# Pacing the Pool queue's indirect scatters into the two slot tables

A Trainium2 kernel in raw Bass, reviewed for correctness before it was run.

## The reference

~~~python
import numpy as np
import jax
import jax.numpy as jnp
def _softmax(x, axis=-1):
    return jax.nn.softmax(x, axis=axis)
def _gelu(x):
    return jax.nn.gelu(x, approximate=True)
def _silu(x):
    return jax.nn.silu(x)
def _sigmoid(x):
    return jax.nn.sigmoid(x)
def _layernorm(x, axis=-1, eps=1e-05):
    m = jnp.mean(x, axis=axis, keepdims=True)
    v = jnp.var(x, axis=axis, keepdims=True)
    return (x - m) / jnp.sqrt(v + eps)
def _scatter_add(tgt, idx, src, axis=0):
    return tgt.at[idx].add(src)
def _segment_sum(src, seg, n):
    return jax.ops.segment_sum(src, seg, n)
kernel_name = 'mk_gnn_preln_d2_gnn_r32_56fd28'
def setup_inputs(seed: int=0):
    np.random.seed(seed)
    _w = jnp.asarray
    def _rec_inputs():
        import jax
        import jax.numpy as jnp
        _gk = jax.random.key(seed)
        x = -0.0003713 + 1 * jax.random.normal(jax.random.fold_in(_gk, 1), (50000, 256), jnp.float32)
        _s = jax.random.randint(jax.random.fold_in(_gk, 2), (12500,), 0, 50000, jnp.int32)
        _d = jax.random.randint(jax.random.fold_in(_gk, 3), (12500,), 0, 50000, jnp.int32)
        _loop = jnp.arange(50000, dtype=jnp.int32)
        src = jnp.concatenate([_s, _d, _loop])
        dst = jnp.concatenate([_d, _s, _loop])
        _o = jnp.argsort(dst, stable=True)
        src = src[_o]
        dst = dst[_o]
        return (x, src, dst)
    x, src, dst = _rec_inputs()
    def _L0_gnn_setup():
        import jax, jax.numpy as jnp
        import numpy as np
        N_NODES = 50000
        N_EDGES = 25000
        D_IN = 256
        D_OUT = 256
        BN_EPS = 1e-05
        def _forward(x, edge_index, w1, b1, gamma, beta, w2, b2, w_gcn, b_gcn):
            n = x.shape[0]
            h = x @ w1.T + b1
            mean = jnp.mean(h, axis=0)
            var = jnp.var(h, axis=0)
            h = (h - mean) * jax.lax.rsqrt(var + BN_EPS) * gamma + beta
            h = jax.nn.relu(h)
            h = h @ w2.T + b2
            xw = h @ w_gcn.T
            src = jnp.concatenate([edge_index[0], jnp.arange(n, dtype=edge_index.dtype)])
            dst = jnp.concatenate([edge_index[1], jnp.arange(n, dtype=edge_index.dtype)])
            deg = jax.ops.segment_sum(jnp.ones_like(dst, dtype=xw.dtype), dst, num_segments=n)
            dinv = jnp.where(deg > 0, jax.lax.rsqrt(jnp.maximum(deg, 1.0)), 0.0)
            norm = dinv[src] * dinv[dst]
            msgs = xw[src] * norm[:, None]
            out = jax.ops.segment_sum(msgs, dst, num_segments=n) + b_gcn
            return out
        key = jax.random.key(seed)
        ks = jax.random.split(key, 8)
        x = jax.random.normal(ks[0], (N_NODES, D_IN), dtype=jnp.float32)
        edge_index = jax.random.randint(ks[1], (2, N_EDGES), 0, N_NODES, dtype=jnp.int64)
        s1 = 1.0 / np.sqrt(D_IN)
        s2 = 1.0 / np.sqrt(D_OUT)
        w1 = jax.random.uniform(ks[2], (D_OUT, D_IN), jnp.float32, -s1, s1)
        b1 = jax.random.uniform(ks[3], (D_OUT,), jnp.float32, -s1, s1)
        gamma = jnp.ones((D_OUT,), jnp.float32)
        beta = jnp.zeros((D_OUT,), jnp.float32)
        w2 = jax.random.uniform(ks[4], (D_OUT, D_OUT), jnp.float32, -s2, s2)
        b2 = jax.random.uniform(ks[5], (D_OUT,), jnp.float32, -s2, s2)
        w_gcn = jax.random.uniform(ks[6], (D_OUT, D_OUT), jnp.float32, -s2, s2)
        b_gcn = jnp.zeros((D_OUT,), jnp.float32)
        return {'x': x, 'edge_index': edge_index, 'w1': w1, 'b1': b1, 'gamma': gamma, 'beta': beta, 'w2': w2, 'b2': b2, 'w_gcn': w_gcn, 'b_gcn': b_gcn}
    _L0_gnn_all = _L0_gnn_setup()
    _L0_gnn_in = {k: v for k, v in _L0_gnn_all.items() if k in ('w1', 'b1', 'gamma', 'beta', 'w2', 'b2', 'w_gcn', 'b_gcn')}
    del _L0_gnn_all
    def _L1_gnn_setup():
        import jax, jax.numpy as jnp
        import numpy as np
        N = 50000
        E = 50000
        D = 256
        H = 8
        DH = D // H
        key = jax.random.key(seed)
        ks = jax.random.split(key, 12)
        s = 1.0 / np.sqrt(D)
        inp = {'x': jax.random.normal(ks[0], (N, D), dtype=jnp.float32), 'row': jax.random.randint(ks[1], (E,), 0, N), 'col': jax.random.randint(ks[2], (E,), 0, N), 'Wq': jax.random.normal(ks[3], (D, D), dtype=jnp.float32) * s, 'bq': jax.random.normal(ks[4], (D,), dtype=jnp.float32) * s, 'Wk': jax.random.normal(ks[5], (D, D), dtype=jnp.float32) * s, 'bk': jax.random.normal(ks[6], (D,), dtype=jnp.float32) * s, 'Wv': jax.random.normal(ks[7], (D, D), dtype=jnp.float32) * s, 'bv': jax.random.normal(ks[8], (D,), dtype=jnp.float32) * s, 'Wo': jax.random.normal(ks[9], (D, D), dtype=jnp.float32) * s, 'bo': jax.random.normal(ks[10], (D,), dtype=jnp.float32) * s}
        return inp
    _L1_gnn_all = _L1_gnn_setup()
    _L1_gnn_in = {k: v for k, v in _L1_gnn_all.items() if k in ('Wq', 'bq', 'Wk', 'bk', 'Wv', 'bv', 'Wo', 'bo')}
    del _L1_gnn_all
    return {'x': x, 'src': src, 'dst': dst, 'L0_gnn_w1': _L0_gnn_in['w1'], 'L0_gnn_b1': _L0_gnn_in['b1'], 'L0_gnn_gamma': _L0_gnn_in['gamma'], 'L0_gnn_beta': _L0_gnn_in['beta'], 'L0_gnn_w2': _L0_gnn_in['w2'], 'L0_gnn_b2': _L0_gnn_in['b2'], 'L0_gnn_w_gcn': _L0_gnn_in['w_gcn'], 'L0_gnn_b_gcn': _L0_gnn_in['b_gcn'], 'L1_gnn_Wq': _L1_gnn_in['Wq'], 'L1_gnn_bq': _L1_gnn_in['bq'], 'L1_gnn_Wk': _L1_gnn_in['Wk'], 'L1_gnn_bk': _L1_gnn_in['bk'], 'L1_gnn_Wv': _L1_gnn_in['Wv'], 'L1_gnn_bv': _L1_gnn_in['bv'], 'L1_gnn_Wo': _L1_gnn_in['Wo'], 'L1_gnn_bo': _L1_gnn_in['bo']}
def reference(x, src, dst, L0_gnn_w1, L0_gnn_b1, L0_gnn_gamma, L0_gnn_beta, L0_gnn_w2, L0_gnn_b2, L0_gnn_w_gcn, L0_gnn_b_gcn, L1_gnn_Wq, L1_gnn_bq, L1_gnn_Wk, L1_gnn_bk, L1_gnn_Wv, L1_gnn_bv, L1_gnn_Wo, L1_gnn_bo):
    import jax
    import jax.numpy as jnp
    def _L0_gnn_ref(x, edge_index, w1, b1, gamma, beta, w2, b2, w_gcn, b_gcn):
        import jax, jax.numpy as jnp
        import numpy as np
        N_NODES = 50000
        N_EDGES = 25000
        D_IN = 256
        D_OUT = 256
        BN_EPS = 1e-05
        def _forward(x, edge_index, w1, b1, gamma, beta, w2, b2, w_gcn, b_gcn):
            n = x.shape[0]
            h = x @ w1.T + b1
            mean = jnp.mean(h, axis=0)
            var = jnp.var(h, axis=0)
            h = (h - mean) * jax.lax.rsqrt(var + BN_EPS) * gamma + beta
            h = jax.nn.relu(h)
            h = h @ w2.T + b2
            xw = h @ w_gcn.T
            src = jnp.concatenate([edge_index[0], jnp.arange(n, dtype=edge_index.dtype)])
            dst = jnp.concatenate([edge_index[1], jnp.arange(n, dtype=edge_index.dtype)])
            deg = jax.ops.segment_sum(jnp.ones_like(dst, dtype=xw.dtype), dst, num_segments=n)
            dinv = jnp.where(deg > 0, jax.lax.rsqrt(jnp.maximum(deg, 1.0)), 0.0)
            norm = dinv[src] * dinv[dst]
            msgs = xw[src] * norm[:, None]
            out = jax.ops.segment_sum(msgs, dst, num_segments=n) + b_gcn
            return out
        return _forward(x, edge_index, w1, b1, gamma, beta, w2, b2, w_gcn, b_gcn)
    def _L1_gnn_ref(x, row, col, Wq, bq, Wk, bk, Wv, bv, Wo, bo):
        import jax, jax.numpy as jnp
        import numpy as np
        N = 50000
        E = 50000
        D = 256
        H = 8
        DH = D // H
        n = x.shape[0]
        scaling = DH ** (-0.5)
        q = (x @ Wq + bq).reshape(n, DH, H) * scaling
        k = (x @ Wk + bk).reshape(n, DH, H)
        v = (x @ Wv + bv).reshape(n, DH, H)
        s = jnp.einsum('edh,edh->eh', q[row], k[col])
        m = jax.ops.segment_max(s, row, num_segments=n)
        e = jnp.exp(s - m[row])
        z = jax.ops.segment_sum(e, row, num_segments=n)
        a = e / z[row]
        out = jax.ops.segment_sum(a[:, None, :] * v[col], row, num_segments=n)
        return out.reshape(n, -1) @ Wo + bo
    edge_index = jnp.stack([src, dst])
    h = jnp.maximum(_layernorm(x, axis=-1), 0.0)
    x = x + _L0_gnn_ref(h, edge_index, L0_gnn_w1, L0_gnn_b1, L0_gnn_gamma, L0_gnn_beta, L0_gnn_w2, L0_gnn_b2, L0_gnn_w_gcn, L0_gnn_b_gcn)
    h = jnp.maximum(_layernorm(x, axis=-1), 0.0)
    x = x + _L1_gnn_ref(h, src, dst, L1_gnn_Wq, L1_gnn_bq, L1_gnn_Wk, L1_gnn_bk, L1_gnn_Wv, L1_gnn_bv, L1_gnn_Wo, L1_gnn_bo)
    return x
_drawn_inputs = setup_inputs
def setup_inputs(seed=0):
    import zlib
    import numpy as np
    out = dict(_drawn_inputs(seed))
    spreads = {'L0_gnn_gamma': (1.0, 0.2), 'L0_gnn_beta': (0.0, 0.366), 'L0_gnn_b_gcn': (0.0, 0.1)}
    factors = {'L0_gnn_b1': 8.0, 'L0_gnn_b2': 2.724, 'L1_gnn_bq': 8.0, 'L1_gnn_bk': 8.0}
    for name, (base, spread) in spreads.items():
        noise = np.random.default_rng([zlib.crc32(name.encode()), seed]).standard_normal(out[name].shape)
        drawn = base * np.exp(spread * noise) if base else spread * noise
        out[name] = jnp.asarray(drawn.astype(out[name].dtype))
    for name, factor in factors.items():
        out[name] = (out[name] * factor).astype(out[name].dtype)
    return out
~~~

## The kernel before

This version passed the check below.

Parts that the change does not touch are left out, as marked.

~~~python
from contextlib import ExitStack
import concourse.bass as bass
from concourse import mybir
F32 = mybir.dt.float32
BF16 = mybir.dt.bfloat16
F16 = mybir.dt.float16
I32 = mybir.dt.int32
ALU = mybir.AluOpType
ACT = mybir.ActivationFunctionType
AX = mybir.AxisListType
P = 128
D = 256
KC = D // P
H = 8
DH = D // H
ROWS = 4
TILE = P * ROWS
SLOTS = 8
CLASSES = 8
BODY = 6
TAKEN = 16
LAYERS = 8
RING = 6
SHORT = 3
FAR = 1 << 17
NONE = -3.0e38
SCALE = float(DH) ** -0.5
LOW = -1.0e30
EPS = 1e-5
HIST = 6
PEAKS, WEIGHTS = 0, H
STATE = 2 * H
# ... lines 33 to 101 left out
def over_columns(eng, turns, lag, step):
    assert lag < SLOTS
    def turn(i, first, after):
        for k in range(SLOTS if not after else lag):
            def at(l):
                back, slot = divmod(k - l, SLOTS)
                if (first and back < 0) or (after and back == 0):
                    return None
# ... lines 110 to 128 left out
def build(nc, x, src, dst, w1, b1, gamma, beta, w2, b2, w_gcn, b_gcn,
          wq, bq, wk, bk, wv, bv, wo, bo, out):
    plan = Plan(x.shape[0], src.shape[0])
    NT, TAB, COLS, WIDTH = plan.tiles, plan.table, plan.cols, plan.wide
    FOUND = (plan.most_takes + plan.most_beside) * TAKEN
    SLOT_WORDS = P * plan.subtiles
    def dram(name, shape, dt=F32):
        return nc.dram_tensor(name, shape, dt, kind="Internal").ap()
# ... lines 137 to 146 left out
    with ExitStack() as ctx:
        def sb(name, shape, dt=F32, where=ctx):
            return where.enter_context(nc.sbuf_tensor(name, shape, dt))
        in_use = []
        def sem(name):
            in_use.append(nc.alloc_semaphore(name))
            return in_use[-1]
        def pool_dma_sem(name):
            return nc.alloc_semaphore(name)
        def end_part():
# ... lines 157 to 161 left out
            for s in in_use:
                nc.release_semaphore(s)
# ... lines 164 to 210 left out
        held = nc.alloc_semaphore("held")
# ... lines 212 to 215 left out
        with ExitStack() as part:
# ... lines 217 to 237 left out
            ps = [part.enter_context(nc.psum_tensor(f"prep_ps{i}", [P, 512], F32)) for i in range(4)]
# ... lines 239 to 250 left out
            vchain = sem("prep_vector_chain")
            best = sb("edge_best", [P, SLOTS], where=part)
            best_ready = sem("edge_best_ready")
            replaced = sem("edge_replaced")
# ... lines 255 to 257 left out
            class_ps = part.enter_context(nc.psum_tensor("class_ps", [P, 512], F32))
# ... lines 259 to 280 left out
            with nc.Block() as block:
# ... lines 282 to 380 left out
                def _(dve):
# ... lines 382 to 433 left out
                    with dve.Fori(0, takes) as i:
                        for h in range(2):
                            v.max(out=best[:, :], in_=words[:, :]).then_inc(best_ready, 1)
                            hold(dve, best_ready, i * 2 + (h + 1))
                            v.tensor_copy(found[:, bass.ds(i * TAKEN + h * SLOTS, SLOTS)], best[:, :].bitcast(I32))
                            v.match_replace(out=words[:, :], in_to_replace=best[:, :], in_values=words[:, :],
                                            imm_value=NONE).then_inc(replaced, 1)
# ... lines 441 to 506 left out
                        if third < 2:
                            link(v.tensor_tensor(b_rest[:, third, :], left, b_thirds[:, third, :], ALU.subtract))
                            left = b_rest[:, third, :]
                    link(v.tensor_scalar(b_out[:, :], b_thirds[:, 0, :], ident[:, 0:1], None, ALU.mult))
                    for third in (1, 2):
                        link(v.scalar_tensor_tensor(b_out[:, :], b_thirds[:, third, :], ident[:, third:third + 1], b_out[:, :], ALU.mult, ALU.add))
                    dve.wait_ge(w_peaks_ready, 1)
                    link(v.tensor_scalar(unscale[:, :], w_peaks[:, :], 2.0 ** -100, 2.0 ** -13, ALU.max, ALU.mult))
                    link(v.reciprocal(w_scale[:, :], unscale[:, :]))
                    link(v.tensor_scalar(w_flat, w_flat, w_scale[:, 0:1], None, ALU.mult))
                    by_head = w_qkv[:, :, :].rearrange("p k (n d h) -> p (k n) h d", n=3, h=H)
                    hi = w_qkv_hi[:, :, :].rearrange("p k (n h d) -> p (k n) h d", n=3, h=H)
                    lo = w_qkv_lo[:, :, :].rearrange("p k (n h d) -> p (k n) h d", n=3, h=H)
                    link(v.tensor_copy(b_qkv[:, :].rearrange("p (n h d) -> p n h d", n=3, h=H),
                                       b_raw[:, :].rearrange("p (n d h) -> p n h d", n=3, h=H)))
                    link(v.tensor_copy(hi, by_head))
                    link(v.tensor_tensor(lo, by_head, hi, ALU.subtract))
        end_part()
        with ExitStack() as part:
            two = range(2)
            xb = [sb(f"a_x{u}", [P, ROWS, D], where=part) for u in two]
            stats = [sb(f"a_stats{u}", [P, ROWS, 6], where=part) for u in two]
            moments = [sb(f"a_moments{u}", [P, ROWS, 2], where=part) for u in two]
            std = [sb(f"a_std{u}", [P, ROWS], where=part) for u in two]
            rstd = [sb(f"a_rstd{u}", [P, ROWS], where=part) for u in two]
            shift = [sb(f"a_shift{u}", [P, ROWS], where=part) for u in two]
            hn = [sb(f"a_hn{u}", [P, ROWS, D], where=part) for u in two]
            ht = [sb(f"a_ht{u}", [P, KC, TILE], where=part) for u in two]
            h1 = [sb(f"h1_{u}", [P, KC, TILE], where=part) for u in two]
            zero = sb("zero", [P, 2 * D], where=part)
            third = HIST // 2
            hot_hi = [sb(f"hot_hi{w}", [P, third, NT * ROWS], F16, where=part) for w in two]
            hot_lo = [sb(f"hot_lo{w}", [P, third, 2, P], F16, where=part) for w in two]
            bn_stats = sb("bn_stats", [P, KC, NT * 6], where=part)
            bn_moments = sb("bn_moments", [P, KC, 2], where=part)
            bn_scale = sb("bn_scale", [P, KC], where=part)
            bn_shift = sb("bn_shift", [P, KC], where=part)
            x_loaded = [sem(f"a_x_loaded{u}") for u in two]
            stats_ready = [sem(f"a_stats_ready{u}") for u in two]
            moments_ready = [sem(f"a_moments_ready{u}") for u in two]
            std_ready = [sem(f"a_std_ready{u}") for u in two]
            rstd_ready = [sem(f"a_rstd_ready{u}") for u in two]
            shift_ready = [sem(f"a_shift_ready{u}") for u in two]
            hn_ready = [sem(f"a_hn_ready{u}") for u in two]
            turned = [sem(f"a_turned{u}") for u in two]
            ht_ready = [sem(f"a_ht_ready{u}") for u in two]
            product_ready = [sem(f"a_product_ready{u}") for u in two]
            h1_ready = [sem(f"a_h1_ready{u}") for u in two]
            h1_counted = [sem(f"a_h1_counted{u}") for u in two]
            h1_stored = [sem(f"a_h1_stored{u}") for u in two]
            hot_ready = [sem(f"hot_ready{w}") for w in two]
            hot_used = [sem(f"hot_used{w}") for w in two]
            zeroed = pool_dma_sem("tables_zeroed")
            dst_put = pool_dma_sem("dst_put")
            zero_ready = sem("zero_ready")
            with ExitStack() as inner, nc.Block() as block:
                hist_ps = [inner.enter_context(nc.psum_tensor(f"hist_ps{i}", [P, NT * ROWS], F32)) for i in two]
                turn_ps = [inner.enter_context(nc.psum_tensor(f"a_turn_ps{u}", [P, KC * TILE], F32)) for u in two]
                h1_ps = inner.enter_context(nc.psum_tensor("a_h1_ps", [P, KC * TILE], F32))
                @block.sync
                def _(sp):
                    def step(at):
                        if (here := at(0)) is None:
                            return
                        i, u = here
                        tile = i * 2 + u
                        if not isinstance(i, int) or i > 0:
                            sp.wait_ge(hn_ready[u], i)
                        if isinstance(tile, int) and tile == NT - 1:
                            rows = x[tile * TILE:plan.n, :].rearrange("(p r) d -> p (r d)", r=ROWS)
                            sp.dma_start(xb[u][0:plan.last_p, :, :].rearrange("p r d -> p (r d)"), rows).then_inc(x_loaded[u], 16)
                        else:
                            sp.dma_start(xb[u][:, :, :].rearrange("p r d -> p (r d)"), row_block(x, tile)).then_inc(x_loaded[u], 16)
                    over_tiles(sp, plan, 0, step)
                @block.gpsimd
                def _(pool):
                    pool.memset(zero[:, :], 0.0).then_inc(zero_ready, 1)
                    pool.wait_ge(zero_ready, 1)
                    for table in (src_slots, dst_slots):
                        pool.dma_start(table.rearrange("(p s) o -> p (s o)", p=P), zero[:, 0:plan.subtiles].bitcast(I32)).then_inc(zeroed, 16)
                    for table, width in ((state_table, STATE), (agg_table, D)):
                        pool.dma_start(table[TAB:TAB + 2 * P, :].rearrange("(p r) d -> p r d", p=P),
                                       zero[:, 0:2 * width].rearrange("p (r d) -> p r d", r=2)).then_inc(zeroed, 16)
                    pool.wait_ge(zeroed, 64)
                    for k in range(WIDTH):
                        nc.gpsimd.indirect_dma_start(out=dst_slots, out_offset=bass.IndirectOffsetOnAxis(ap=dst_goal[:, k:k + 1], axis=0),
                                                     in_=dst_word[:, k:k + 1], in_offset=None,
                                                     bounds_check=SLOT_WORDS - 1, oob_is_err=False).then_inc(dst_put, 16)
                    pool.wait_ge(dst_put, 16 * WIDTH)
                @block.scalar
                def _(act):
                    def step(at):
                        if at(4) is not None:
                            i, u = at(4)
                            act.wait_ge(h1_ready[u], i + 1)
                            act.dma_start(h1_table[bass.ds((i * 2 + u) * P, P), :], h1[u][:, :, :].rearrange("p k c -> p (k c)")).then_inc(h1_stored[u], 16)
                        if at(3) is not None:
                            i, u = at(3)
                            act.wait_ge(product_ready[u], i + 1)
                            act.wait_ge(h1_stored[u], 16 * i)
                            act.wait_ge(h1_counted[u], i)
                            for oc in range(KC):
                                last = nc.scalar.activation(h1[u][:, oc, :], h1_ps[:, oc * TILE:(oc + 1) * TILE],
                                                            ACT.Identity, bias=bn_in[:, 0, oc:oc + 1])
                            last.then_inc(h1_ready[u], 1)
                        if at(1) is not None:
                            i, u = at(1)
                            act.wait_ge(turned[u], i + 1)
                            act.wait_ge(product_ready[u], i)
                            for kc in range(KC):
                                last = nc.scalar.activation(ht[u][:, kc, :], turn_ps[u][:, kc * TILE:(kc + 1) * TILE], ACT.Copy)
                            last.then_inc(ht_ready[u], 1)
                        if at(0) is not None:
                            i, u = at(0)
                            act.wait_ge(moments_ready[u], i + 1)
                            act.wait_ge(shift_ready[u], i)
                            nc.scalar.activation(std[u][:, :], moments[u][:, :, 1], ACT.Sqrt, bias=eps_col[:, 0:1]).then_inc(std_ready[u], 1)
                            act.wait_ge(shift_ready[u], i + 1)
                            act.wait_ge(turned[u], i)
                            for j in range(ROWS):
                                last = nc.scalar.activation(hn[u][:, j, :], xb[u][:, j, :], ACT.Relu,
                                                            bias=shift[u][:, j:j + 1], scale=rstd[u][:, j:j + 1])
                            last.then_inc(hn_ready[u], 1)
                    over_tiles(act, plan, 4, step)
                    for u in two:
                        act.wait_ge(h1_stored[u], 16 * (NT // 2))
                @block.tensor
                def _(pe):
                    def step(at):
                        if at(1) is not None:
                            i, u = at(1)
                            tile = i * 2 + u
                            fixed = isinstance(tile, int)
                            for w in two:
                                pe.wait_ge(hot_ready[w], tile + 1)
                                for c in range(third):
                                    first = fixed and tile == 0 and w == 0 and c == 0
                                    end = fixed and tile == NT - 1 and w == 1 and c == third - 1
                                    for b in two:
                                        last = nc.tensor.matmul(hist_ps[b][:, :], hot_lo[w][:, c, b, :], hot_hi[w][:, c, :],
                                                                start=first, stop=end)
                                last.then_inc(hot_used[w], 1)
                            pe.wait_ge(hn_ready[u], i + 1)
                            pe.wait_ge(ht_ready[u], i)
                            for kc in range(KC):
                                for j in range(ROWS):
                                    last = nc.tensor.transpose(turn_ps[u][:, kc * TILE + j * P:kc * TILE + (j + 1) * P],
                                                               hn[u][:, j, kc * P:(kc + 1) * P], ident[:, :])
                            last.then_inc(turned[u], 1)
                        if at(2) is not None:
                            i, u = at(2)
                            pe.wait_ge(ht_ready[u], i + 1)
                            pe.wait_ge(h1_ready[1 - u], i + u)
                            for oc in range(KC):
                                for kc in range(KC):
                                    last = nc.tensor.matmul(h1_ps[:, oc * TILE:(oc + 1) * TILE], w1_t[:, kc, oc * P:(oc + 1) * P],
                                                            ht[u][:, kc, :], start=kc == 0, stop=kc == KC - 1)
                            last.then_inc(product_ready[u], 1)
                    over_tiles(pe, plan, 2, step)
                @block.vector
                def _(dve):
                    v = nc.vector
                    def one_hots(tile, w):
                        hold(dve, hot_used[w], tile)
                        for c in range(third):
                            col = bass.ds(tile * HIST + (w * third + c), 1)
                            v.tensor_scalar(hot_hi[w][:, c, :], lane[:, 0:NT * ROWS], dst_hi[:, col], None, ALU.is_equal)
                        last = v.tensor_tensor(hot_lo[w][:, :, :, :].rearrange("p c b q -> p (c b) q"),
                                               lane[:, 0:P].unsqueeze(1).to_broadcast([P, 2 * third, P]),
                                               lo_pair[:, bass.ds(tile * HIST + w * third, third), :].rearrange("p c b -> p (c b)")
                                               .unsqueeze(2).to_broadcast([P, 2 * third, P]), ALU.is_equal)
# ... lines 678 to 724 left out
            HOTS = 8
            ints = sb("sort_ints", [P, 3, SLOTS], I32, where=part)
            fields = [sb(f"sort_fields{h}", [P, 3, SLOTS], where=part) for h in halves]
            subtile = [sb(f"sort_subtile{h}", [P, SLOTS], where=part) for h in halves]
            hot = [sb(f"sort_hot{k}", [P, subtiles], F16, where=part) for k in range(HOTS)]
            lane_hot = [sb(f"sort_lane_hot{k}", [P, P], F16, where=part) for k in range(HOTS)]
            base = sb("sort_base", [P, subtiles], F16, where=part)
            chosen = [sb(f"sort_chosen{h}", [P, subtiles], where=part) for h in halves]
            rank = [sb(f"sort_rank{h}", [P, SLOTS], where=part) for h in halves]
            address = [sb(f"sort_address{h}", [P, SLOTS], where=part) for h in halves]
            outside = [sb(f"sort_outside{h}", [P, SLOTS], where=part) for h in halves]
            src_goal = sb("src_goal", [P, FOUND], I32, where=part)
            staged_goal = [sb(f"staged_goal{h}", [P, SLOTS], I32, where=part) for h in halves]
            staged_word = [sb(f"staged_word{h}", [P, SLOTS], I32, where=part) for h in halves]
            roots = sb("roots", [P, subtiles], where=part)
            root_t = sb("root_t", [P, 4, P], where=part)
# ... lines 741 to 755 left out
            src_goals_ready = sem("src_goals_ready")
            src_put = [pool_dma_sem(f"src_put{h}") for h in halves]
            slots_written = sem("slots_written")
            slots_loaded = sem("slots_loaded")
# ... lines 760 to 778 left out
            with ExitStack() as inner, nc.Block() as block:
                mix_ps = [inner.enter_context(nc.psum_tensor(f"mix_ps{u}", [P, ROWS * D], F32)) for u in two]
                prefix = [inner.enter_context(nc.psum_tensor(f"sort_prefix{h}", [P, 512], F32)) for h in halves]
                total = inner.enter_context(nc.psum_tensor("sort_total", [P, 512], F32))
                degree = inner.enter_context(nc.psum_tensor("sort_degree", [P, 512], F32))
# ... lines 784 to 906 left out
                def _(dve):
# ... lines 908 to 932 left out
                    def sort_take(i, h):
                        n = i * 2 + (h + 1)
                        w = found[:, bass.ds(i * TAKEN + h * SLOTS, SLOTS)]
                        v.tensor_scalar(ints[:, 0, :], w, 22, 0x1FE, ALU.logical_shift_right, ALU.bitwise_and)
                        v.tensor_scalar(ints[:, 1, :], w, 31, None, ALU.logical_shift_right)
# ... lines 938 to 943 left out
                    def sort_hot(i, m):
                        h, k = divmod(m, SLOTS)
                        wait_past(dve, placed, i * TAKEN + (m + 1 - HOTS))
                        v.tensor_scalar(hot[m % HOTS][:, :], lane[:, 0:subtiles], subtile[h][:, k:k + 1], None, ALU.is_equal)
# ... lines 948 to 952 left out
                    def sort_rank(i, m):
                        h, k = divmod(m, SLOTS)
                        hold_past(dve, rank_ready, i * TAKEN + (m - 1))
                        dve.wait_ge(prefix_ready, i * TAKEN + (m + 1))
                        v.scalar_tensor_tensor(chosen[m % 2][:, :], prefix[m % 2][:, 0:subtiles], 1.0, hot[m % HOTS][:, :], ALU.mult, ALU.mult,
                                               accum_out=rank[h][:, k:k + 1]).then_inc(rank_ready, 1)
                        if k == SLOTS - 1:
                            n = i * 2 + (h + 1)
                            hold(dve, rank_ready, i * TAKEN + (m + 1))
                            v.tensor_scalar(outside[h][:, :], subtile[h][:, :], float(subtiles), float(1 << 20), ALU.is_ge, ALU.mult)
                            v.scalar_tensor_tensor(address[h][:, :], rank[h][:, :], float(subtiles), subtile[h][:, :],
                                                   ALU.mult, ALU.add).then_inc(address_ready, 1)
                            dve.wait_ge(address_ready, n)
                            v.tensor_tensor(src_goal[:, bass.ds(i * TAKEN + h * SLOTS, SLOTS)], address[h][:, :], outside[h][:, :], ALU.add).then_inc(src_goals_ready, 1)
                    def sort_columns(i, m, count):
                        for m in range(m, m + count):
                            if m % SLOTS == 0:
                                sort_take(i, m // SLOTS)
                            sort_hot(i, m)
                            for back, work in ((1, sort_base), (2, sort_rank)):
                                turn, at = (i, m - back) if m >= back else (i + -1, m - back + TAKEN)
                                if isinstance(turn, int) and turn < 0:
                                    continue
                                if work is sort_base and at % 4 < 3:
                                    continue
                                work(turn, at)
                    def body(b, with_sort):
                        m = 0
                        for t in range(BODY):
                            if not isinstance(b, int) or b * BODY + t > 0:
                                back, u = divmod(t - 1, 2)
                                mix_tile(b * (BODY // 2) + back, u)
                            if with_sort:
                                sort_columns(b, m, chunk[t])
                                m += chunk[t]
                    body(0, True)
                    with dve.Fori(1, beside) as b:
                        body(b, True)
                    with dve.Fori(beside, plan.bodies) as b:
                        body(b, False)
                    for t in range(plan.bodies * BODY - 1, NT):
                        mix_tile(t // 2, t % 2)
                    with dve.Fori(0, after) as s:
                        sort_columns(s + beside, 0, TAKEN)
                    end = takes + -1
                    sort_base(end, TAKEN - 1)
                    for m in (TAKEN - 2, TAKEN - 1):
                        sort_rank(end, m)
                    done = [0]
                    def chain(ins):
                        done[0] += 1
                        ins.then_inc(tables, 1)
                        dve.wait_ge(tables, done[0])
                    hold(dve, base_ready, takes * 4)
                    hold(dve, placed, takes * TAKEN + 1)
                    v.reduce_max(over[:, 0:1], base[:, :], axis=AX.X)
                    chain(v.reduce_max(over[:, 1:2], degree[:, 0:subtiles], axis=AX.X))
                    v.tensor_scalar(over[:, 0:1], over[:, 0:1], float(P), None, ALU.is_gt)
                    chain(v.tensor_scalar(over[:, 1:2], over[:, 1:2], float(LAYERS), None, ALU.is_gt))
                    v.tensor_copy(both[:, 1:2], dst_over[:, :])
                    v.tensor_tensor(both[:, 0:1], over[:, 0:1], over[:, 1:2], ALU.max).then_inc(over_ready, 1)
                    dve.wait_ge(over_summed, 1)
                    v.tensor_scalar(slow[:, :], total[:, 0:1], 1.0, None, ALU.min)
                    chain(v.tensor_scalar(unsorted[:, :], total[:, 1:2], 1.0, None, ALU.min))
                    v.tensor_scalar(over[:, 0:1], slow[:, :], -1.0, 1.0, ALU.mult, ALU.add)
                    chain(v.tensor_scalar(over[:, 1:2], unsorted[:, :], -1.0, 1.0, ALU.mult, ALU.add))
                    v.tensor_scalar(over[:, 2:3], all_cols[:, :], slow[:, 0:1], 1.0, ALU.mult, ALU.max)
                    v.tensor_scalar(over[:, 3:4], all_cols[:, :], unsorted[:, 0:1], 1.0, ALU.mult, ALU.max)
                    chain(v.tensor_scalar(own_degree[:, :], degree[:, 0:subtiles], over[:, 0:1], None, ALU.mult))
                    v.tensor_copy(slow_cols[:, :], over[:, 2:3])
                    v.tensor_scalar(slow_tiles[:, :], slow[:, :], float(NT - 1), 1.0, ALU.mult, ALU.add)
                    v.tensor_copy(sum_cols[:, :], over[:, 3:4])
                    v.tensor_scalar(neg_one[:, :], over[:, 1:2], -1.0, None, ALU.mult)
                    for l in range(LAYERS):
                        v.tensor_scalar(absent[:, :, l], own_degree[:, :], float(l), LOW, ALU.is_le, ALU.mult)
                    dve.wait_ge(slots_loaded, 32)
                    v.tensor_scalar(slots_i[:, 0, :, :], slots[:, :, :], 16, None, ALU.logical_shift_right)
                    chain(v.tensor_scalar(slots_i[:, 1, :, :], slots[:, :, :], 0xFFFF, None, ALU.bitwise_and))
                    chain(v.tensor_copy(slots_f[:, :, :, :], slots_i[:, :, :, :]))
                    v.tensor_scalar(slot_lane[:, :], slots_f[:, 0, 0, :], over[:, 0:1], -float(P), ALU.mult, ALU.add)
                    v.tensor_scalar(sum_lane[:, :], slots_f[:, 0, 1, :], neg_one[:, 0:1], float(P), ALU.mult, ALU.add)
                    v.tensor_scalar(vacant[:, 0, :], slots_f[:, 0, 0, :], float(P), slow[:, 0:1], ALU.is_lt, ALU.max)
                    chain(v.tensor_scalar(vacant[:, 1, :], slots_f[:, 0, 1, :], float(P), unsorted[:, 0:1], ALU.is_lt, ALU.max))
                    v.scalar_tensor_tensor(slot_node[:, :], vacant[:, 0, :], float(FAR), slots_f[:, 1, 0, :], ALU.mult, ALU.add)
                    v.scalar_tensor_tensor(sum_node[:, :], vacant[:, 1, :], float(FAR), slots_f[:, 1, 1, :], ALU.mult, ALU.add)
                @block.gpsimd
                def _(pool):
                    beside, after, takes = load_takes(pool)
                    def put_by_src(i, h):
                        hold(pool, src_goals_ready, i * 2 + (h + 1))
                        hold_past(pool, src_put[h], i * 16 * SLOTS)
                        at = bass.ds(i * TAKEN + h * SLOTS, SLOTS)
                        pool.tensor_copy(staged_goal[h][:, :], src_goal[:, at])
                        pool.tensor_copy(staged_word[h][:, :], src_word[:, at]).then_inc(src_staged, 1)
                        hold(pool, src_staged, i * 2 + (h + 1))
                        for k in range(SLOTS):
                            nc.gpsimd.indirect_dma_start(out=src_slots, out_offset=bass.IndirectOffsetOnAxis(ap=staged_goal[h][:, k:k + 1], axis=0),
                                                         in_=staged_word[h][:, k:k + 1], in_offset=None,
                                                         bounds_check=SLOT_WORDS - 1, oob_is_err=False).then_inc(src_put[h], 16)
                    for h in halves:
                        put_by_src(0, h)
                    with pool.Fori(1, takes) as i:
                        for h in halves:
                            put_by_src(i, h)
                    for h in halves:
                        hold(pool, src_put[h], takes * 16 * SLOTS)
                    pool.sem_inc(slots_written, 1)
        end_part()
        def wait_past(eng, s, value):
            if not isinstance(value, int) or value > 0:
                eng.wait_ge(s, value)
        def gather(rows, table, index):
            return nc.gpsimd.indirect_dma_start(out=rows, out_offset=None, in_=table,
                                                in_offset=bass.IndirectOffsetOnAxis(ap=index, axis=0))
        def scatter(table, index, rows, **how):
            return nc.gpsimd.indirect_dma_start(out=table, out_offset=bass.IndirectOffsetOnAxis(ap=index, axis=0),
                                                in_=rows, in_offset=None, **how)
        subtiles = NT * ROWS
        with ExitStack() as part, nc.Block() as block:
            word = sb("sum_word", [P, 1], I32, where=part)
            ints = sb("sum_ints", [P, 4], I32, where=part)
            parts = sb("sum_parts", [P, 4], where=part)
            place = sb("sum_place", [P, 1], where=part)
            odd_i = sb("sum_odd_i", [P, 1], I32, where=part)
            odd = sb("sum_odd", [P, 1], where=part)
            live = sb("sum_live", [P, 1], where=part)
            node = sb("sum_from", [P, 1], where=part)
            key = sb("sum_key", [P, 1], where=part)
            apart = sb("sum_apart", [P, 1], where=part)
            from_i = sb("sum_from_i", [P, 1], I32, where=part)
            goal = sb("sum_goal", [P, 1], I32, where=part)
            same = sb("sum_same", [P, P], where=part)
            rank_of = sb("sum_rank_of", [P, P], where=part)
            rank = sb("sum_rank", [P, 1], where=part)
            got = sb("sum_got", [P, D], where=part)
            summed = sb("sum_summed", [P, D], where=part)
            across = part.enter_context(nc.psum_tensor("sum_across", [P, 512], F32))
            sum_ps = part.enter_context(nc.psum_tensor("sum_ps", [P, 512], F32))
            column_free = sem("sum_column_free")
            decoding = sem("sum_decoding")
            staged = sem("sum_staged")
            across_ready = sem("sum_across_ready")
            ranked = sem("sum_ranked")
            goal_ready = sem("sum_goal_ready")
            gathered = pool_dma_sem("sum_gathered")
            scattered = pool_dma_sem("sum_scattered")
            sum_ready = sem("sum_sum_ready")
            summed_ready = sem("sum_summed_ready")
            def load_columns(eng):
                return eng.value_load(sum_cols[0:1, 0:1], min_val=1, max_val=FOUND)
            @block.gpsimd
            def _(pool):
                columns = load_columns(pool)
                pool.sem_inc(column_free, 1)
                with pool.Fori(0, columns) as n:
                    hold(pool, staged, n + 1)
                    gather(got[:, :], y_table, from_i[:, 0:1]).then_inc(gathered, 16)
                    hold(pool, summed_ready, n + 1)
                    hold(pool, goal_ready, n + 1)
                    scatter(agg_table, goal[:, 0:1], summed[:, :], compute_op=ALU.add).then_inc(scattered, 16)
                    hold(pool, scattered, n * 16 + 16)
                    pool.sem_inc(column_free, 1)
            @block.vector
            def _(dve):
                columns = load_columns(dve)
                v = nc.vector
                with dve.Fori(0, columns) as n:
                    steps = 8
                    done = [0]
                    def link(ins):
                        done[0] += 1
                        ins.then_inc(decoding, 1)
                        dve.wait_ge(decoding, n * steps + done[0])
                    hold(dve, column_free, n + 1)
                    link(v.tensor_copy(word[:, :], found[:, bass.ds(n, 1)]))
                    v.tensor_scalar(ints[:, 0:1], word[:, :], 22, 0x1FE, ALU.logical_shift_right, ALU.bitwise_and)
                    v.tensor_scalar(ints[:, 1:2], word[:, :], 31, None, ALU.logical_shift_right)
                    v.tensor_scalar(ints[:, 2:3], word[:, :], 14, 0x1FC, ALU.logical_shift_right, ALU.bitwise_and)
                    link(v.tensor_scalar(ints[:, 3:4], word[:, :], 0xFFFF, None, ALU.bitwise_and))
                    link(v.tensor_copy(parts[:, :], ints[:, :]))
                    link(v.tensor_scalar(place[:, :], parts[:, 0:1], 0.5, -1.0, ALU.mult, ALU.add))
                    v.tensor_scalar(live[:, :], place[:, :], 250.0, unsorted[:, 0:1], ALU.is_lt, ALU.mult)
# ... lines 1135 to 1169 left out
        with ExitStack() as part, nc.Block() as block:
# ... lines 1171 to 1223 left out
            turn_ps = part.enter_context(nc.psum_tensor("c_turn_ps", [P, KC * TILE], F32))
            sum_ps = part.enter_context(nc.psum_tensor("c_sum_ps", [P, ROWS * D], F32))
            qkv_ps = [part.enter_context(nc.psum_tensor(f"c_qkv_ps{i}", [P, ROWS * D], F32)) for i in range(2)]
# ... lines 1227 to 1461 left out
        with ExitStack() as part, nc.Block() as block:
# ... lines 1463 to 1497 left out
            across = part.enter_context(nc.psum_tensor("slow_across", [P, 512], F32))
            sum_ps = part.enter_context(nc.psum_tensor("slow_sum_ps", [P, 512], F32))
            spread_ps = part.enter_context(nc.psum_tensor("slow_spread_ps", [P, H * P], F32))
# ... lines 1501 to 1655 left out
        with ExitStack() as part, nc.Block() as block:
            HEADS = ROWS * H
# ... lines 1658 to 1683 left out
            turn_ps = part.enter_context(nc.psum_tensor("e_turn_ps", [P, ROWS, 2 * P], F16))
            prefix_ps = part.enter_context(nc.psum_tensor("e_prefix_ps", [P, ROWS, P], F32))
            q_ps = [part.enter_context(nc.psum_tensor(f"e_q_ps{b}", [P, 2, D], F32)) for b in two]
            small_ps = part.enter_context(nc.psum_tensor("e_small_ps", [P, 512], F32))
            mean_ps = [part.enter_context(nc.psum_tensor(f"e_mean_ps{kc}", [P, TILE], F32)) for kc in range(KC)]
            out_ps = part.enter_context(nc.psum_tensor("e_out_ps", [P, 2, D], F32))
# ... lines 1690 to 1982 left out
INPUTS = ["x", "src", "dst"] + ["L0_gnn_" + k for k in ("w1", "b1", "gamma", "beta", "w2", "b2", "w_gcn", "b_gcn")] + \
    ["L1_gnn_" + k for k in ("Wq", "bq", "Wk", "bk", "Wv", "bv", "Wo", "bo")]
def kernel(**inputs):
# ... lines 1986 to 1990 left out
    for name in INPUTS:
        a = np.ascontiguousarray(inputs[name])
        arrays[f"in_{name}"] = a
        args.append(nc.dram_tensor(f"in_{name}", a.shape, mybir.dt.from_np(a.dtype), kind="ExternalInput").ap())
    out = nc.dram_tensor("out", list(arrays["in_x"].shape), F32, kind="ExternalOutput").ap()
# ... lines 1996 to 1998 left out
~~~

## The change

The edge words are placed in `dst_slots` and `src_slots` by many [128, 1] indirect scatters issued back to back from the Pool queue. The change keeps the number of outstanding scatters small: before scatter `k` is issued, Pool waits until the count on the scatter semaphore shows `k - 1` of the earlier ones done, so about two are in flight at a time. The destination table paces itself on `dst_put`, the source table on `src_put[h]` of its half. The closing waits for the full counts stay as they were.

~~~diff
--- before.py
+++ after.py
@@ -588,8 +588,10 @@
                         pool.dma_start(table[TAB:TAB + 2 * P, :].rearrange("(p r) d -> p r d", p=P),
                                        zero[:, 0:2 * width].rearrange("p (r d) -> p r d", r=2)).then_inc(zeroed, 16)
                     pool.wait_ge(zeroed, 64)
                     for k in range(WIDTH):
+                        if k > 1:
+                            pool.wait_ge(dst_put, 16 * (k - 1))
                         nc.gpsimd.indirect_dma_start(out=dst_slots, out_offset=bass.IndirectOffsetOnAxis(ap=dst_goal[:, k:k + 1], axis=0),
                                                      in_=dst_word[:, k:k + 1], in_offset=None,
                                                      bounds_check=SLOT_WORDS - 1, oob_is_err=False).then_inc(dst_put, 16)
                     pool.wait_ge(dst_put, 16 * WIDTH)
@@ -1045,8 +1047,10 @@
                         pool.tensor_copy(staged_goal[h][:, :], src_goal[:, at])
                         pool.tensor_copy(staged_word[h][:, :], src_word[:, at]).then_inc(src_staged, 1)
                         hold(pool, src_staged, i * 2 + (h + 1))
                         for k in range(SLOTS):
+                            if k > 1:
+                                hold(pool, src_put[h], i * 16 * SLOTS + 16 * (k - 1))
                             nc.gpsimd.indirect_dma_start(out=src_slots, out_offset=bass.IndirectOffsetOnAxis(ap=staged_goal[h][:, k:k + 1], axis=0),
                                                          in_=staged_word[h][:, k:k + 1], in_offset=None,
                                                          bounds_check=SLOT_WORDS - 1, oob_is_err=False).then_inc(src_put[h], 16)
                     for h in halves:
~~~

## The check

The check is the build for the chip, then a run in the instruction-level simulator with its race detector on. The run must end, and the outputs must be finite and agree with the reference within bounds. The ways it can end:

A. it passes
B. a data race: two accesses to the same memory (SBUF, PSUM or DRAM) that nothing orders, a PSUM bank conflict among them
C. a semaphore race: a wait that different increments can meet, or an increment or clear that is not ordered with a wait and can change what the wait sees
D. deadlock or hang: instructions wait on each other for ever, whether the build finds the cycle, the simulator stops, or the run times out
E. NaN or inf turns up in an output or on the way
F. wrong values: finite, but they differ from the reference by more than the check allows
G. a read of memory that was never written or still holds another tile's data, or an access out of bounds
H. the build refuses the kernel: no space, an operand or instruction that the hardware rules do not allow, or a check of the builder such as low-precision accumulation
I. the chip stops the program with an error

## The review, before the run

Only Pool's issue order against its own DMA completions changes. No operand, shape, address or arithmetic is touched.

**Counts and progress.** In the `dst_slots` loop, `k` scatters have been issued before scatter `k`, so up to 16k can be posted. The new wait asks for 16(k-1), which is always reachable. In `put_by_src`, trip `i` starts behind `hold_past(pool, src_put[h], i * 16 * SLOTS)`, which is all that half has issued. Within the trip the targets run from 128i+16 at k=2 to 128i+96 at k=7, against 128i+32 to 128i+112 issued. The closing `takes * 16 * SLOTS` is unchanged. No deadlock.

**Expressions.** `hold` already takes both a plain integer (the calls with `i` = 0) and a loop value times a constant plus a constant. `i * 16 * SLOTS + 16 * (k - 1)` is the same form. Six more holds per half is modest beside the sort code on the vector engine. A build refusal is unlikely.

**Data.** `staged_goal[h]` and `staged_word[h]` are rewritten only after `hold_past` has seen the half's full count, which the change keeps. The copies reach the DMAs through `src_staged`. `dst_goal` and `dst_word` are not rewritten in that loop. The zero fill of both tables is complete at `pool.wait_ge(zeroed, 64)`. Readers wait for the full totals: `16 * WIDTH`, or both halves and then `slots_written`. The new waits protect no buffer, so meeting one early corrupts nothing. The scatters' mutual order is no worse than before. Values, NaN and unwritten reads are unaffected.

**The semaphores: the place of least trust.** The old code waits on `dst_put` and `src_put[h]` only at totals that need every increment issued so far. For such a wait there is just one set of increments that can meet it. The new waits are partial totals with a further DMA outstanding on the same semaphore:

- At k=2, scatters 0 and 1 are both issued, each with `.then_inc(dst_put, 16)`, and Pool does `wait_ge(dst_put, 16)`. Scatter 0 alone can meet it, scatter 1 alone can, or on the chip a mix of their single-engine increments.
- At k=3 three are issued and the wait is for 32. Scatter 2 can stand in for an unfinished earlier one.
- In `put_by_src`, trip 0, k=2, the same happens with `src_put[h]` at 16. In trip `i` it happens at 128i+16, up to k=7 with 96 of a possible 112 in the trip.

Nothing orders these completions. Issue from one Pool queue does not: the Trainium skill's page "DMA: Bandwidth & Descriptors" says that DMAs through the same engine and queue are not ordered in completion. It also says that two DMAs in flight on one semaphore can fill a count before the earlier one has landed, and it recommends one semaphore per in-flight slot. Elsewhere in this kernel, `x_loaded[u]` and `h1_stored[u]` each have one DMA in flight, and `scattered` is waited to its full count in every trip.

A detector that asks which increments satisfy a wait should stop at the first such wait, k=2 of the `dst_put` loop. Two alternating semaphores, each waited to its full count before reuse, would give the same depth without the ambiguity. Waiting for 16k would also remove it, with one scatter in flight.

The main way to pass is a detector that treats one Pool queue as completing in order. Then the increments are ordered and each partial total names one set.

Chances: A 0.25, B 0.03, C 0.66, D 0.02, E 0.00, F 0.01, G 0.01, H 0.02, I 0.00.

Forecast: C.

## The result

The version failed with a semaphore race.

~~~text
SemaphoreRace: Pool (I-516) waits for semaphore $150 dst_put >= 16, which can be met by Pool (I-510) (incremented it to 16) and also by Pool (I-513) (incremented it to 32): on hardware the wait may pass after either.
~~~

## The repair

A later version passed the same check. Against the failing version:

~~~diff
--- before.py
+++ after.py
@@ -583,20 +583,20 @@
                     pool.memset(zero[:, :], 0.0).then_inc(zero_ready, 1)
                     pool.wait_ge(zero_ready, 1)
                     for table in (src_slots, dst_slots):
                         pool.dma_start(table.rearrange("(p s) o -> p (s o)", p=P), zero[:, 0:plan.subtiles].bitcast(I32)).then_inc(zeroed, 16)
                     for table, width in ((state_table, STATE), (agg_table, D)):
                         pool.dma_start(table[TAB:TAB + 2 * P, :].rearrange("(p r) d -> p r d", p=P),
                                        zero[:, 0:2 * width].rearrange("p (r d) -> p r d", r=2)).then_inc(zeroed, 16)
                     pool.wait_ge(zeroed, 64)
                     for k in range(WIDTH):
-                        if k > 1:
-                            pool.wait_ge(dst_put, 16 * (k - 1))
+                        if k > 0:
+                            pool.wait_ge(dst_put, 16 * k)
                         nc.gpsimd.indirect_dma_start(out=dst_slots, out_offset=bass.IndirectOffsetOnAxis(ap=dst_goal[:, k:k + 1], axis=0),
                                                      in_=dst_word[:, k:k + 1], in_offset=None,
                                                      bounds_check=SLOT_WORDS - 1, oob_is_err=False).then_inc(dst_put, 16)
                     pool.wait_ge(dst_put, 16 * WIDTH)
                 @block.scalar
                 def _(act):
                     def step(at):
                         if at(4) is not None:
                             i, u = at(4)
@@ -1042,20 +1042,20 @@
                     beside, after, takes = load_takes(pool)
                     def put_by_src(i, h):
                         hold(pool, src_goals_ready, i * 2 + (h + 1))
                         hold_past(pool, src_put[h], i * 16 * SLOTS)
                         at = bass.ds(i * TAKEN + h * SLOTS, SLOTS)
                         pool.tensor_copy(staged_goal[h][:, :], src_goal[:, at])
                         pool.tensor_copy(staged_word[h][:, :], src_word[:, at]).then_inc(src_staged, 1)
                         hold(pool, src_staged, i * 2 + (h + 1))
                         for k in range(SLOTS):
-                            if k > 1:
-                                hold(pool, src_put[h], i * 16 * SLOTS + 16 * (k - 1))
+                            if k > 0:
+                                hold(pool, src_put[h], i * 16 * SLOTS + 16 * k)
                             nc.gpsimd.indirect_dma_start(out=src_slots, out_offset=bass.IndirectOffsetOnAxis(ap=staged_goal[h][:, k:k + 1], axis=0),
                                                          in_=staged_word[h][:, k:k + 1], in_offset=None,
                                                          bounds_check=SLOT_WORDS - 1, oob_is_err=False).then_inc(src_put[h], 16)
                     for h in halves:
                         put_by_src(0, h)
                     with pool.Fori(1, takes) as i:
                         for h in halves:
                             put_by_src(i, h)
                     for h in halves:
~~~

## Which parts matter

Each of these was run through the same check:

- only the part of the repair at lines 592 to 593 (from `if k > 1:`) of the failing version: failed with a semaphore race ("SemaphoreRace: Pool (I-4475) waits for semaphore $187 src_put0 >= 16, which can be met by Pool (I-4469) (incremented it to 16) and also by Pool (I-4472) (incremented it to 32): on hardware the wait may pass after either.")
- only the part of the repair at lines 1051 to 1052 (from `if k > 1:`) of the failing version: failed with a semaphore race, as before

## Why

**The lines.** The destination loop issues scatters that all carry `.then_inc(dst_put, 16)`. The change put this in front of scatter `k`:

`if k > 1:` / `pool.wait_ge(dst_put, 16 * (k - 1))`

When Pool reaches that wait, `k` scatters have been issued, worth 16k. The wait asks for one scatter fewer than that, and nothing in a count says which scatter is the missing one.

**The message.** `dst_put >= 16` can only be the wait at k=2, where 16 * (2 - 1) = 16. The closing wait is for `16 * WIDTH`, and reaching k=2 requires `WIDTH` of at least 3. Two scatters are issued before it, k=0 and k=1. These are I-510, which took the count to 16, and I-513, which took it to 32. No wait stands between those two issues, because the guard is `k > 1`, and no completion order holds between them. Either increment alone lifts `dst_put` to 16, so the wait does not identify scatter 0 as finished. That is the tool's complaint: "which can be met by Pool (I-510) ... and also by Pool (I-513)".

The source loop has the same shape. `hold(pool, src_put[h], i * 16 * SLOTS + 16 * (k - 1))` asks for 16 in trip 0 at k=2, when 32 has been issued on `src_put[0]`.

**Why the old version passed.** It waited on these semaphores only at totals: `16 * WIDTH`, `i * 16 * SLOTS` at the head of a trip, and `takes * 16 * SLOTS`. Each total equals everything issued so far, so exactly one set of increments meets it.

**The repair.** Both places become `if k > 0:` with a target of `16 * k` (plus `i * 16 * SLOTS` in the source loop). Before scatter `k`, exactly 16k has been issued in that loop or trip, so the wait needs every increment. The target is what removes the ambiguity: under the old guard `k > 1`, a wait for `16 * k` would by the same arithmetic also need every increment, though that form was not run. The target lowers the depth from k=2 on, and the guard lowers it at k=1. With `k > 0`, scatter 1 is not issued until scatter 0 has posted, so two scatters on one semaphore are never in flight together. At k=0 the source loop is covered by `hold_past(pool, src_put[h], i * 16 * SLOTS)`.

This cures the ambiguity rather than hiding it, because each wait now means what its number says. The price is one scatter in flight per semaphore instead of about two.

**Parts.** Both places are needed. With only the `dst_slots` part repaired, the run got past that loop and failed at `src_put0 >= 16`, met by I-4469 and I-4472; this is half 0, trip 0, k=2. With only the `src_slots` part repaired, it failed with a semaphore race "as before". That message is not printed in full, but the unrepaired `dst_put` wait is the evident cause.

The staging copies, the zero fill, the bounds checks and the closing waits are the same in both versions and have nothing to do with the failure.

**Not settled.** Each run stops at its first race, so the waits from k=3 on and those on `src_put[1]` were never named, though the arithmetic is the same. A form that keeps two in flight, with two alternating semaphores each waited to its full count, was not run. Dropping the added waits altogether gives back the earlier version, which passed.

## On a chip

The ambiguity is real on a chip: the Trainium skill's page "DMA: Bandwidth & Descriptors" says that two DMAs in flight on one semaphore can fill a count before the earlier one has landed. Harm to values is not visible in the code shown, because these waits only pace the issue, while staged buffers are rewritten only after full totals and the closing waits for full totals are unchanged. The reads of the tables are in lines left out. No chip run is shown.

## The review in hindsight

The review named the fault, the letter and the first wait that would be flagged: "k=2 of the `dst_put` loop". The deciding step was to set the issued count beside the awaited count, 32 against 16, and to observe that "Scatter 0 alone can meet it, scatter 1 alone can". It then asked whether one Pool queue orders completions and answered no from a skill page instead of assuming it.

It was also right to separate two questions: "The new waits protect no buffer, so meeting one early corrupts nothing" disposed of wrong values, yet it did not take that as a reason to pass. Its remark that waiting for 16k would remove the race matches the repair that passed. Its other suggestion, two alternating semaphores, was not run.

## What to carry to other kernels

When a change adds a wait on a DMA semaphore, write the largest count that can have been issued by then, from any engine, beside the count awaited. If the wait asks for less than that, and the DMAs are unordered, different increments can meet it and the check can report a semaphore race, even if the wait only paces issue and guards no data. Issue from one queue does not order completions: wait for the full total, or follow the skill's advice of one semaphore per in-flight slot, each waited to its full count. When the same pattern was added in two places, repair both, since the checker stops at the first.
